# A change to a kernel

A Trainium2 kernel in raw Bass. Each change is traced through the code before it is run; then its result is given, and at the end why.

## The inputs

From the reference program:

~~~python
kernel_name = 'mk_gnn_resnorm_d4_gnn_r16_9bc49c'
~~~

The reference program's inputs, by name, type and shape:

~~~text
x: float32 [3125, 128]
src: int32 [50000]
dst: int32 [50000]
edge_attr_128: float32 [50000, 128]
edge_weight: float32 [50000]
L0_gnn_W1: float32 [128, 128]
L0_gnn_b1: float32 [128]
L0_gnn_W2: float32 [128, 128]
L0_gnn_b2: float32 [128]
L0_gnn_W3: float32 [128, 128]
L0_gnn_b3: float32 [128]
L1_gnn_weight_l: float32 [128, 128]
L1_gnn_weight_r: float32 [128, 128]
L1_gnn_att: float32 [1, 4, 32]
L1_gnn_bias: float32 [128]
L2_gnn_W_f: float32 [384, 128]
L2_gnn_b_f: float32 [128]
L2_gnn_W_s: float32 [384, 128]
L2_gnn_b_s: float32 [128]
L3_gnn_conv_W: float32 [10, 128, 128]
L3_gnn_conv_b: float32 [10, 128]
L3_gnn_ln_g: float32 [10, 128]
L3_gnn_ln_b: float32 [10, 128]
L3_gnn_res_W: float32 [128, 128]
L3_gnn_res_b: float32 [128]
L3_gnn_res_g: float32 [128]
L3_gnn_res_beta: float32 [128]
~~~

## The kernel

This version passes the check below. Parts that the changes do not touch are left out, as marked.

~~~python
import numpy as np
import concourse.bass as bass
from concourse import mybir
F32 = mybir.dt.float32
I32 = mybir.dt.int32
BF16 = mybir.dt.bfloat16
ALU = mybir.AluOpType
ACT = mybir.ActivationFunctionType
AX = mybir.AxisListType
N = 3125
E = 50000
D = 128
T = 125
NS = N // T
# ... lines 15 to 31 left out
        self.eng.wait_ge(self.sem, self.base + self.n)
class Semaphores:
    def __init__(self, nc):
        self.nc, self.taken, self.c, self.stages = nc, [], {}, 0
    def take(self, name):
        self.taken.append(self.nc.alloc_semaphore(name))
        return self.taken[-1]
    def begin(self, c):
        self.c = c
        self.stages += 1
        c["ticks"] = self.take(f"ticks_{self.stages}")
    def end(self):
        self.nc.clear_and_free_semaphores(self.taken)
        self.nc.all_engine_barrier()
        self.taken = []
        self.begin(self.c)
def dram_scratch(nc):
    return {
        "edges": nc.dram_tensor("edge_list", [E + 128, 4], F32).ap(),
        "adj": nc.dram_tensor("adjacency", [NSP, 128, NS, BW], F32).ap(),
        "dinv": nc.dram_tensor("dinv_row", [N], F32).ap(),
        "h_r": nc.dram_tensor("gat_source_rows", [N, D], F32).ap(),
# ... lines 54 to 59 stand in the diff
    s_c = c["sems"].take("constants_step")
    with nc.Block() as block:
        @block.gpsimd
        def _(pool):
            o = Order(pool, s_c)
            ramp_i = c["h_t"][:, 0:640].bitcast(I32)
            nc.gpsimd.iota(ramp_i, [[1, 640]], base=0, channel_multiplier=0)
            nc.gpsimd.iota(c["lane_i"][:, :], [[0, 1]], base=0, channel_multiplier=1)
            nc.gpsimd.memset(c["ones"][:, :], 1.0)
            nc.gpsimd.memset(c["ident"][:, :], 0.0)
            nc.gpsimd.memset(c["center_w"][:, :], -1.0 / D)
            o.link(nc.gpsimd.memset(c["mean_w"][:, :], 1.0 / D))
            o.link(nc.gpsimd.tensor_copy(c["ramp"][:, :], ramp_i))
            o.link(nc.gpsimd.tensor_copy(c["lane"][:, :], c["lane_i"][:, :]))
            o.link(nc.gpsimd.affine_select(out=c["ident"][:, :], in_=c["ident"][:, :], compare_op=ALU.not_equal,
                                           fill=1.0, base=0, pattern=[[-1, 128]], channel_multiplier=1))
            o.link(nc.gpsimd.affine_select(out=c["center_w"][:, :], in_=c["center_w"][:, :], compare_op=ALU.not_equal,
                                           fill=1.0 - 1.0 / D, base=0, pattern=[[-1, 128]], channel_multiplier=1))
GC = -(-NG // 128)
EL = 128 - G
NXQ = -(-NS // 4)
SUB = 3
BW = 450
GB = BW // G
NSP = -(-N // BW)
# ... lines 85 to 92 left out
def edge_lanes(nc, c, d, x_src, x_dst, x_w, x, columns):
    from contextlib import ExitStack
    with ExitStack() as ctx:
# ... lines 96 to 150 left out
        (s_ld, s_ls, s_lw, s_pad, s_el, s_st, s_ask, s_thr, s_self, s_mask, s_wp, s_v, s_bl, s_cn, s_sr, s_sz, s_ex, s_sm, s_of, s_sh, s_bg,
         s_lt, s_tab, s_p, s_lx, s_xt, s_xc) = (c["sems"].take("lanes_" + n) for n in names)
        s_row = [c["sems"].take(f"search_row_gathered_{k}") for k in range(GC)]
        s_gl = [c["sems"].take(f"lanes_gathered_{k}") for k in range(GC)]
        s_fix = c["sems"].take("lanes_made_local")
# ... lines 156 to 217 left out
        def _(pe):
# ... lines 219 to 233 left out
            pe.wait_ge(s_ex, 1)
# ... lines 235 to 250 left out
        def _(dve):
# ... lines 252 to 264 left out
            o.link(vec.tensor_tensor(node[:, 0, :, :], node[:, 1, :, :], own[:, 0, :].unsqueeze(2).to_broadcast([128, GC, G]), ALU.add))
# ... lines 266 to 290 left out
            vec.tensor_scalar(ind[:, :, :], ind[:, :, :], -1.0, None, ALU.is_equal).then_inc(s_bg, 1)
# ... lines 292 to 298 left out
            vec.tensor_tensor(extra[:, :], more[:, :], final[:, :], ALU.add).then_inc(s_ex, 1)
# ... lines 300 to 304 left out
            for k in range(GC):
                i = vec.tensor_scalar(begun[:, k, :], c["ramp"][:, 0:UO], base[:, k:k + 1], None, ALU.is_ge)
# ... lines 307 to 312 left out
def build_adjacency(nc, c, d, stage, ly):
    from contextlib import ExitStack
    with ExitStack() as ctx:
# ... lines 316 to 342 left out
        (s_p, s_oh, s_mm, s_ev, s_om, s_oo, s_omm, s_oc, s_od, s_blk, s_loc, s_dg, s_xs, s_xp, s_xl, s_xv,
         s_af, s_ao, s_d, s_v, s_in, s_rt, s_n, s_t, s_c) = (c["sems"].take("build_" + n) for n in names)
# ... lines 345 to 355 left out
        def _(pool):
# ... lines 357 to 365 left out
            for b in range(NSP):
                lo, hi = bounds(pool, b)
                with pool.Fori(lo, hi) as i:
# ... lines 369 to 371 left out
                    g.tensor_scalar(xohr[:, 0:T], c["ramp"][:, 0:T], more[:, 0:1], None, ALU.is_equal)
                    wait_alone(pool, c, s_loc, i + 1)
                    g.tensor_scalar(xcell[:, :], c["ramp"][:, 0:CELLS], local[:, 0:1], more[:, 2:3], ALU.is_equal, ALU.mult).then_inc(s_oo, 1)
        @block.vector
        def _(dve):
# ... lines 377 to 390 left out
            for n, (b, j, u) in enumerate(units):
# ... lines 392 to 394 left out
                if n not in byact:
                    vec.tensor_tensor(ohr[:, k, 0:m, 0:T], c["ramp"][:, 0:T].unsqueeze(1).to_broadcast([128, m, T]),
                                      tab[:, 0, g0:g0 + m].unsqueeze(2).to_broadcast([128, m, T]), ALU.is_equal)
                for q, g in enumerate(u):
                    i = vec.tensor_scalar(cell[:, k, q, :], c["ramp"][:, 0:CELLS], tab[:, 1, g:g + 1], tab[:, 2, g:g + 1], ALU.is_equal, ALU.mult)
                i.then_inc(s_oh, 1)
                if n == PLACED_AT:
# ... lines 402 to 404 left out
                    vec.tensor_scalar(steps[:, :], c["ramp"][0:1, 0:UO], float(EL), float(EL), ALU.mult, ALU.add).then_inc(s_xv, 1)
# ... lines 406 to 427 left out
        def _(pe):
# ... lines 429 to 441 left out
            for n, (b, j, u) in enumerate(units):
                pe.wait_ge(s_oh, n + 1)
# ... lines 444 to 468 left out
        def _(act):
            act.sem_inc(s_oc, 1)
            def onehots(n):
                b, j, u = units[n]
                k, m = n % RING, len(u)
                at = byact.index(n)
                if at >= 1:
                    act.wait_ge(s_ao, at)
                for q, g in enumerate(u):
                    i = nc.scalar.activation(far[:, q, :], c["ramp"][:, 0:T], ACT.Abs, bias=tab[:, 0, g:g + 1], scale=-1.0)
                i.then_inc(s_af, 1)
                act.wait_ge(s_af, at + 1)
                nc.scalar.activation(ohr[:, k, 0:m, 0:T], far[:, 0:m, :], ACT.Relu, bias=1.0, scale=-1.0).then_inc(s_ao, 1)
# ... lines 482 to 487 left out
            for n in range(EARLY):
                if n in byact:
                    onehots(n)
            for n, (b, j, u) in enumerate(units):
# ... lines 492 to 498 left out
                if n + EARLY in byact:
                    onehots(n + EARLY)
# ... lines 501 to 524 left out
def shared_tensors(nc):
    def sb(name, shape, dt=F32):
        return nc.alloc_sbuf_tensor(name, shape, dt)
    return {
        "sems": Semaphores(nc),
        "ramp": sb("ramp", [128, 640]),
        "lane_i": sb("lane_i", [128, 1], I32), "lane": sb("lane", [128, 1]),
        "ones": sb("ones", [128, 128]), "ident": sb("ident", [128, 128]), "mean_w": sb("mean_w", [128, 128]), "center_w": sb("center_w", [128, 128]),
        "pair_src": sb("pair_src", [128, KP], I32), "pair_dst": sb("pair_dst_local", [128, KP]),
# ... lines 534 to 555 left out
PQ = 4
KP = NU + NS - 1
KP += -KP % 32
NPB = KP // PQ
# ... lines 560 to 562 left out
class EdgePath:
    def __init__(self, nc, c, d, ctx, x_src, x_dst, room):
# ... lines 565 to 573 left out
        self.after = sb("pairs_up_to_tile", [NS - 1, 1])
# ... lines 575 to 588 left out
        (self.s_ls, self.s_ld, self.s_pad, self.s_rm, self.s_p, self.s_v, self.s_bl, self.s_cn, self.s_ps, self.s_gr, self.s_pk, self.s_sf, self.s_pr,
         self.s_pd, self.s_dl, self.s_tr, self.s_tc, self.s_st, self.s_sh, self.s_nb, self.s_bm, self.s_bt, self.s_bs, self.s_ba, self.s_bc, self.s_pt) = (
            c["sems"].take("path_" + n) for n in names)
        self.o = None
    def loads(self, act):
        cut, mid = 128 * 128 * (UTL - 1), 128 * (E // 128)
        act.wait_ge(self.s_pad, 1)
        for row, x, sem in ((self.dst_i, self.x_dst, self.s_ld), (self.src_i, self.x_src, self.s_ls)):
            act.dma_start(row[:, 0:UTL - 1, :], x[0:cut].rearrange("(t p e) -> p t e", p=128, e=128)).then_inc(sem, 16)
            act.dma_start(row[0:FULL, UTL - 1, :], x[cut:mid].rearrange("(p e) -> p e", e=128)).then_inc(sem, 16)
            act.dma_start(row[FULL:FULL + 1, UTL - 1, 0:LAST], x[mid:E].unsqueeze(0)).then_inc(sem, 16)
    def stores(self, act, n):
        if n == 9:
            act.wait_ge(self.s_tc, 1)
            act.dma_start(self.d["pair_dst"].rearrange("(a k) e -> k a e", a=4), self.dstt[:, :, :]).then_inc(self.s_st, 16)
# ... lines 604 to 626 left out
    def tensor(self, pe, n):
# ... lines 628 to 646 left out
        if n == 7:
            pe.wait_ge(self.s_dl, 2)
            for a in range(4):
                m = nc.tensor.transpose(ps[0:KC, 1, a * 128:(a + 1) * 128], c["pair_dst"][:, a * KC:(a + 1) * KC], c["ident"][:, :])
            m.then_inc(self.s_tr, 1)
            pe.wait_ge(self.s_sh, 1)
            for w, k in enumerate((2, 0)):
                nc.tensor.matmul(ps[:, k, 0:KP], self.step[:, w, :], c["pair_dst"][:, :], start=True, stop=False)
                o, i = ((1, KP), (0, KP - 1)) if w == 0 else ((0, KP - 1), (1, KP))
                m = nc.tensor.matmul(ps[:, k, o[0]:o[1]], self.edge[:, w, :], c["pair_dst"][:, i[0]:i[1]], start=False, stop=True)
# ... lines 657 to 671 left out
    def vector(self, dve, n):
        c, ps, vec, breaks = self.c, self.ps, self.nc.vector, self.breaks
# ... lines 674 to 682 left out
        if n == 2:
            dve.wait_ge(self.s_cn, 1)
            self.o.link(vec.scalar_tensor_tensor(self.after[:, :], c["lane"][0:NS - 1, 0:1], 1.0, ps[0:NS - 1, 0, 0:1], ALU.add, ALU.add))
            vec.tensor_scalar(self.passed[:, :], c["ramp"][0:NS - 1, 0:KP], self.after[:, 0:1], None, ALU.is_ge).then_inc(self.s_ps, 1)
        if n == 4:
            dve.wait_ge(self.s_gr, 1)
            self.o.link(vec.tensor_tensor(self.unit[:, :], c["ramp"][:, 0:KP], ps[:, 1, 0:KP], ALU.subtract))
            for t in range(UTL):
                i = vec.tensor_scalar(self.pick[:, t, :], self.unit[:, :], self.lanes[:, t:t + 1], None, ALU.is_equal)
# ... lines 692 to 696 left out
        if n == 6:
            dve.wait_ge(self.s_pd, 1)
            vec.tensor_tensor(c["pair_dst"][:, :], ps[:, 2, 0:KP], self.shift[:, :], ALU.subtract).then_inc(self.s_dl, 1)
            dve.wait_ge(self.s_pr, 1)
            vec.tensor_copy(c["pair_src"][:, :], ps[:, 0, 0:KP]).then_inc(self.s_dl, 1)
        if n == 8:
# ... lines 703 to 705 left out
            for w, k in enumerate((2, 0)):
                vec.tensor_tensor(self.differs[:, w, :], ps[:, k, 0:KP], c["pair_dst"][:, :], ALU.not_equal).then_inc(self.s_bm, 1)
# ... lines 708 to 727 left out
class Layers:
    def __init__(self, nc, c, ctx, tag, weights, vectors, norm, ring=None):
# ... lines 730 to 739 left out
        if ring is not None:
            self.take_weights()
            self.take()
    def take_weights(self):
        self.s_w = self.c["sems"].take(self.tag + "_weights_loaded")
    def take(self):
        self.s_a = [self.c["sems"].take(f"{self.tag}_adjacency_loaded_{k}") for k in range(2)]
    def make_ring(self, nc, ctx):
        sb, _ = scope(nc, ctx)
        self.ring = sb(self.tag + "_adjacency", [128, 2, NS, BW])
        self.take()
        self.s_first = [self.c["sems"].take(f"{self.tag}_first_adjacency_loaded_{k}") for k in range(FIRST_PARTS)]
# ... lines 752 to 754 left out
    def load_layer(self, eng, l):
        eng.dma_start(self.w[:, l, :], self.weights[l]).then_inc(self.s_w, 16)
        for r, v in enumerate(self.vectors):
            eng.dma_start(self.rows[r * self.L + l:r * self.L + l + 1, :], v[l].unsqueeze(0)).then_inc(self.s_w, 16)
# ... lines 759 to 772 left out
class NormTail:
    def __init__(self, nc, c, ctx, tag, other, work=None):
# ... lines 775 to 780 left out
        (self.s_t, self.s_c, self.s_sq, self.s_vr, self.s_ln, self.s_dv, self.s_o, self.s_e) = (c["sems"].take(f"{tag}_{n}") for n in (
# ... lines 782 to 794 left out
    def scalar(self, act, j):
# ... lines 796 to 804 left out
        self.nc.scalar.activation(sq, self.variance[:, 0:n], ACT.Ln, bias=self.eps[:, 0:1]).then_inc(self.s_ln, 1)
        act.wait_ge(self.s_ln, j + 1)
# ... lines 807 to 814 left out
class NormHead:
    def __init__(self, nc, c, tag):
        self.nc, self.c = nc, c
        (self.s_t, self.s_c, self.s_sq, self.s_vr, self.s_ln, self.s_dv, self.s_o) = (c["sems"].take(f"{tag}_{n}") for n in (
# ... lines 819 to 827 left out
    def tensor_variance(self, pe, j):
        n = SPANS[j][1]
        pe.wait_ge(self.s_sq, j + 1)
        if j >= 2:
            pe.wait_ge(self.s_ln, j - 1)
# ... lines 833 to 839 left out
    def scalar_deviation(self, act, j):
        sq = self.sq[j % 2][:, 0:SPANS[j][1]]
        act.wait_ge(self.s_vr, j + 1)
        self.nc.scalar.activation(sq, self.variance[j % 2][:, 0:SPANS[j][1]], ACT.Ln, bias=self.eps[:, 0:1]).then_inc(self.s_ln, 1)
        act.wait_ge(self.s_ln, j + 1)
# ... lines 845 to 854 left out
class NodesOut:
    def __init__(self, nc, c, ctx, norm, out):
# ... lines 857 to 859 left out
        self.s_t, self.s_c = (c["sems"].take("out_" + n) for n in ("tiles_turned", "tiles_copied"))
        self.s_st = [c["sems"].take(f"out_stored_{k}") for k in range(2)]
# ... lines 862 to 883 left out
class TablesTail:
    def __init__(self, nc, c, d, ctx, norm, weights, rows, room, path):
# ... lines 886 to 891 left out
        self.s_w, self.s_m, self.s_p, self.s_r, self.s_c = (c["sems"].take("gat_" + n) for n in (
            "weights_loaded", "tiles_multiplied", "parts_ready", "rest_ready", "sources_copied"))
        self.s_st = [c["sems"].take(f"gat_sources_stored_{k}") for k in range(2)]
    def use(self, ps):
        self.target, self.source = ps[0:T, 0, :, :], ps[0:T, 1, :, :]
    def load(self, eng):
        for k, w in enumerate(self.weights):
            eng.dma_start(self.w[:, k * D:(k + 1) * D], w).then_inc(self.s_w, 16)
    def tensor(self, pe, j):
        if j == 0:
            pe.wait_ge(self.s_w, 32)
# ... lines 903 to 933 left out
class Residual:
    FROM, EVERY = 8, 3
    def __init__(self, nc, c, ctx, l):
# ... lines 937 to 942 left out
        (self.s_y, self.s_sq, self.s_vr, self.s_ln, self.s_dv, self.s_nm, self.s_o, self.s_x) = (c["sems"].take("identity_" + n) for n in (
# ... lines 944 to 971 left out
    def scalar_deviation(self, act, n):
        k = self.at(n)
        if k is not None:
            sq = self.sq[:, 0:SPANS[k][1]]
            act.wait_ge(self.s_vr, k + 1)
            self.nc.scalar.activation(sq, self.variance[:, 0:SPANS[k][1]], ACT.Ln, bias=self.eps[:, 0:1]).then_inc(self.s_ln, 1)
            act.wait_ge(self.s_ln, k + 1)
# ... lines 979 to 997 left out
def gcn_layers(nc, c, d, ly, tail, path=None, branch=None, nodes=None, tables=None, head=None):
# ... lines 999 to 1001 left out
    with ExitStack() as ctx:
# ... lines 1003 to 1018 left out
        (s_hm, s_hs, s_bs, s_br, s_cs, s_vt, s_bm, s_vec, s_sq, s_vr, s_dv, s_nm, s_ln, s_out, s_e) = (
            c["sems"].take(f"{tag}_{n}") for n in names)
# ... lines 1021 to 1032 left out
        def _(sp):
            if tables is not None:
                sp.wait_ge(c["dinv_stored"], 16)
                sp.dma_start(c["dinv_b"][:, :], d["dinv"].unsqueeze(0).to_broadcast([128, N])).then_inc(c["dinv_loaded"], 16)
# ... lines 1037 to 1060 left out
        def _(pe):
            if head is None:
                pe.wait_ge(ly.s_w, ly.loads)
# ... lines 1064 to 1072 left out
            def multiply(l, b):
# ... lines 1074 to 1076 left out
                if m >= 2:
                    pe.wait_ge(s_hs, m - 1)
# ... lines 1079 to 1096 left out
            for n, (l, b, _, cols) in enumerate(blocks):
                if n >= 2:
                    pe.wait_ge(s_br, n - 1)
                for s in range(NS):
                    if b == 0:
                        for k in range(NSP):
                            if s == READY[k][0]:
                                pe.wait_ge(s_hs, l * NSP + k + 1)
# ... lines 1105 to 1145 left out
        def _(act):
# ... lines 1147 to 1159 left out
            for n, (l, b, c0, cols) in enumerate(blocks):
# ... lines 1161 to 1176 left out
                nc.scalar.activation(sq[:, 0:cols], mp[:, 1, 0:cols], ACT.Ln, bias=eps[:, 0:1]).then_inc(s_ln, 1)
                act.wait_ge(s_ln, n + 1)
# ... lines 1179 to 1185 left out
        def _(dve):
            vec = nc.vector
            vec.memset(eps[:, :], EPS).then_inc(s_e, 1)
            if head is None:
                dve.wait_ge(ly.s_w, ly.loads)
# ... lines 1191 to 1193 left out
            if norm:
# ... lines 1195 to 1198 left out
                vec.tensor_tensor(w[:, :, :], w[:, :, :], wm[:, 1, :].unsqueeze(2).to_broadcast([128, L, D]), ALU.subtract).then_inc(s_cs, 1)
# ... lines 1200 to 1204 left out
            def scale(l, b):
# ... lines 1206 to 1208 left out
                vec.tensor_tensor(h[l % 2][:, s0:s0 + k, :], hp[0:T, m % 2, 0:k, :],
                                  c["dinv_n"][:, s0:s0 + k].unsqueeze(2).to_broadcast([T, k, D]), ALU.mult).then_inc(s_hs, 1)
# ... lines 1211 to 1258 left out
PER_SB = SB // PQ
BEHIND = PER_SB + 6
BRIDGE_AT = 30
HOLD = BEHIND + 6
def attention(nc, c, d, att, rows, acc, meanwhile):
    from contextlib import ExitStack
    with ExitStack() as ctx:
# ... lines 1266 to 1281 left out
        oh = sb("att_node_onehot", [128, 4, PQ, T])
# ... lines 1283 to 1292 left out
        half = sb("segment_max_left", [NL, 128])
        top = sb("segment_max", [NL, 128])
        df = sb("score_less_max", [NL, 128])
        wt = sb("weights_by_lane", [NL, 128])
        fall = sb("max_change", [1, HEADS])
        drop = sb("max_change_guarded", [1, HEADS])
        keep = sb("carried_share", [1, HEADS])
        scale = sb("carried_scale", [T, HEADS])
        msg = sb("messages", [128, 2, PQ, HEADS, HW])
        p_z = pb("score_terms_psum", [128, 2, 512])
        p_s = pb("score_psum", [128, 2, 512])
        p_x = pb("lane_psum", [128, 512])
        p_w = pb("weight_psum", [128, 512])
        p_a = pb("pair_sum_psum", [128, 2, 512])
        p_T, p_r, p_c, p_k = p_x[0:NL, 0:128], p_x[0:1, 128:128 + 2 * NL], p_x[0:NL, 384:386], p_x[0:T, 388:388 + HEADS]
        names = ("inputs_loaded", "pool_step", "passes_ready", "att_ready", "first_spread", "first_ready", "sums_cleared", "onehot_t", "distance", "onehot",
                 "terms_sum", "terms_sloped", "terms", "scores", "scores_copied", "scores_turned", "max_so_far", "lane_max", "ends_turned", "ends_copied", "ends_run", "beside",
                 "change", "change_guarded", "side_turned", "side_copied", "left_max", "max", "less_max", "share", "share_spread", "scale",
                 "weights_by_lane", "weights", "weights_copied", "messages", "pair_sums", "rescaled", "node_sums")
        (s_in, s_p, s_ps, s_at, s_fs, s_fr, s_cl, s_oht, s_far, s_oh, s_z, s_lo, s_u, s_s, s_sc, s_T, s_up, s_lt, s_r, s_rc, s_rn, s_bd,
         s_fl, s_dp, s_c, s_cc, s_hf, s_tp, s_d, s_k, s_kk, s_sl, s_x, s_w, s_wc, s_msg, s_A, s_rs, s_O) = (c["sems"].take("att_" + n) for n in names)
        s_g = [c["sems"].take(f"att_sources_gathered_{k}") for k in range(HOLD)]
# ... lines 1315 to 1320 stand in the diff
            return s if r == 0 and 0 <= s < NSB else None
        @block.gpsimd
        def _(pool):
            o = Order(pool, s_p)
            g = nc.gpsimd
            o.link(g.memset(att_bd[:, :], 1.0))
            o.link(g.affine_select(out=att_bd[:, :], in_=att_bd[:, :], compare_op=ALU.is_ge, fill=0.0, base=0,
                                   pattern=[[-HF, HEADS]], channel_multiplier=1))
            o.link(g.affine_select(out=att_bd[:, :], in_=att_bd[:, :], compare_op=ALU.is_ge, fill=0.0, base=HF - 1,
                                   pattern=[[HF, HEADS]], channel_multiplier=-1))
            for b in range(NPB):
                if b >= HOLD:
                    pool.wait_ge(s_msg, b - HOLD + 1)
                for q in range(PQ):
                    pool.indirect_dma_start(xj[:, b % HOLD, q, :], None, d["h_r"],
                                            bass.IndirectOffsetOnAxis(ap=c["pair_src"][:, b * PQ + q:b * PQ + q + 1], axis=0)).then_inc(s_g[b % HOLD], 16)
            for b in range(NPB - HOLD, NPB):
                pool.wait_ge(s_g[b % HOLD], 16 * PQ * (b // HOLD + 1))
        @block.sync
        def _(sp):
            with nc.allow_non_contiguous_dma(reason="one value to a partition"):
                sp.dma_start(att_c[:, :], att.rearrange("o h f -> (h f) o")).then_inc(s_in, 16)
            for b in range(NPB):
                k, s = b % 4, b // PER_SB
                if b == BRIDGE_AT:
                    meanwhile(sp)
                if b % PER_SB == 0:
                    if s >= 3:
                        sp.wait_ge(s_d, s - 2)
                    for h in range(HEADS):
                        sp.dma_start(breaks[h * SB:(h + 1) * SB, s % 3, :, :], d["breaks"][:, s * SB:(s + 1) * SB, :].rearrange("w j e -> j w e")
                                     ).then_inc(s_bk[s % 3], 16)
                if b >= 4:
                    sp.wait_ge(s_oht, b - 3)
                sp.dma_start(dr[:, k, :], d["pair_dst"][b * PQ:(b + 1) * PQ, :].rearrange("k e -> (k e)").unsqueeze(0).to_broadcast([T, L])
# ... lines 1356 to 1367 stand in the diff
        def _(pe):
            def terms(b):
                tile = four(nc, pe, c["pair_tile"], b, NS - 1)
                pe.wait_ge(s_oht, b + 1)
                pe.wait_ge(s_g[b % HOLD], 16 * PQ * (b // HOLD + 1))
                if b >= 2:
                    pe.wait_ge(s_u, b - 1)
                for q in range(PQ):
                    o = p_z[:, b % 2, q * 128:(q + 1) * 128]
                    nc.tensor.matmul(o, xj[:, b % HOLD, q, :], c["ident"][:, :], start=True, stop=False, is_transpose=True)
                    for p in range(PARTS):
                        m = nc.tensor.matmul(o, rows[:, p, bass.ds(tile[q], 1), :].rearrange("r o f -> r (o f)"), oht[:, b % 4, q * 128:(q + 1) * 128],
                                             start=False, stop=p == PARTS - 1)
                m.then_inc(s_z, 1)
            def scores(b):
                s = b // PER_SB
                pe.wait_ge(s_u, b + 1)
                if s >= 2:
                    pe.wait_ge(s_sc, s - 1)
                for q in range(PQ):
                    j = b % PER_SB * PQ + q
                    m = nc.tensor.matmul(p_s[:, s % 2, j:NL:SB], u[:, b % 3, q * 128:(q + 1) * 128], att_bd[:, :], start=True, stop=True)
# ... lines 1390 to 1404 left out
            def weights(s):
# ... lines 1406 to 1411 left out
                nc.tensor.transpose(p_w[:, 0:NL], wt[:, :], c["ident"][0:NL, 0:NL]).then_inc(s_w, 1)
            def scatter(b):
                pe.wait_ge(s_msg, b + 1)
                pe.wait_ge(s_oh, b + 1)
                if b >= 1:
                    pe.wait_ge(s_O, PQ * b)
                for q in range(PQ):
                    m = nc.tensor.matmul(p_a[0:T, q // 2, (q % 2) * SW:(q % 2 + 1) * SW], oh[:, b % 4, q, :],
                                         msg[:, b % 2, q, :, :].rearrange("p h f -> p (h f)"), start=True, stop=True)
                m.then_inc(s_A, 1)
            nc.tensor.matmul(p_x[0:T, 0:NSB], c["ones"][0:1, 0:T], c["pair_dst"][0:1, 0:KP:SB], start=True, stop=True).then_inc(s_fs, 1)
            pe.wait_ge(s_at, 1)
            pe.wait_ge(s_fr, 2)
            for i in range(NPB + BEHIND + 1):
# ... lines 1426 to 1429 left out
                if 2 <= i <= NPB + 1:
# ... lines 1431 to 1433 left out
                if i > BEHIND:
                    scatter(i - BEHIND - 1)
                if at(i, 4) is not None:
                    weights(at(i, 4))
                if i < NPB:
                    terms(i)
        @block.scalar
        def _(act):
            nc.scalar.preload_act_table_set(LOG_EXP)
            def copy_weights(b):
                act.wait_ge(s_w, b // PER_SB + 1)
                if b >= 2:
                    act.wait_ge(s_A, b - 1)
                r = b % PER_SB * PQ
                nc.scalar.copy(msg[:, b % 2, :, :, HF:HW].rearrange("p q h o -> p q (h o)"), p_w[:, 0:NL].rearrange("p (h j) -> p j h", h=HEADS)[:, r:r + PQ, :]
                               ).then_inc(s_wc, 1)
            def onehots(b):
                if b >= 1:
                    act.wait_ge(s_oh, b)
                for q in range(PQ):
                    k = b * PQ + q
                    i = nc.scalar.activation(far[:, q, :], c["ramp"][:, 0:T], ACT.Abs, bias=c["pair_dst"][:, k:k + 1], scale=-1.0)
                i.then_inc(s_far, 1)
# ... lines 1457 to 1462 stand in the diff
                if b >= 2:
                    act.wait_ge(s_u, b - 1)
                nc.scalar.activation(low[:, b % 2, :], p_z[:, b % 2, :], ACT.Copy, scale=SLOPE).then_inc(s_lo, 1)
            def copy_scores(s):
                act.wait_ge(s_s, PER_SB * (s + 1))
                if s >= 1:
                    act.wait_ge(s_T, s)
                nc.scalar.copy(sc_e[:, :], p_s[:, s % 2, 0:NL]).then_inc(s_sc, 1)
            def copy_ends(s):
                act.wait_ge(s_r, s + 1)
                if s >= 1:
                    act.wait_ge(s_dp, s)
                    nc.scalar.copy(ends[:, 0, :, 0:1], run[:, (s - 1) % 2, 0:NE].rearrange("o (h j) -> o h j", h=HEADS)[:, :, SB:SB + 1])
                nc.scalar.copy(ends[:, 0, :, 1:SB + 1], p_r[:, 0:NL].rearrange("o (h j) -> o h j", h=HEADS))
                nc.scalar.copy(ends[:, 1, :, 0:SB], p_r[:, NL:2 * NL].rearrange("o (h j) -> o h j", h=HEADS)).then_inc(s_rc, 1)
            def share(s):
                act.wait_ge(s_dp, s + 1)
                if s >= 1:
                    act.wait_ge(s_kk, s)
                nc.scalar.activation(keep[:, :], drop[:, :], ACT.Exp).then_inc(s_k, 1)
            def exponents(s):
                act.wait_ge(s_d, s + 1)
                if s >= 1:
                    act.wait_ge(s_w, s)
                nc.scalar.activation(wt[:, :], df[:, :], ACT.Exp).then_inc(s_x, 1)
            nc.scalar.activation(acc[:, :, :, :].rearrange("r w s f -> r (w s f)"), c["ramp"][0:T, 0:1].to_broadcast([T, 2 * NS * SW]), ACT.Copy, scale=0.0
                                 ).then_inc(s_cl, 1)
            act.wait_ge(s_ps, 1)
            for i in range(NPB + BEHIND):
# ... lines 1492 to 1495 left out
                if i >= BEHIND:
                    copy_weights(i - BEHIND)
                if 1 <= i <= NPB:
# ... lines 1499 to 1503 left out
                if i >= BEHIND:
                    onehots(i - BEHIND)
        @block.vector
        def _(dve):
# ... lines 1508 to 1511 left out
            for w, o in ((0, 1), (1, 0)):
                i = vec.tensor_copy(passes[:, :, w, :, o:o + SB], c["lane_passes"][0:1, w, :].rearrange("o (s j) -> o s j", j=SB).unsqueeze(2).to_broadcast([1, NSB, HEADS, SB]))
# ... lines 1514 to 1516 left out
            vec.tensor_scalar(first[:, :], p_x[0:T, 0:NSB], c["lane"][0:T, 0:1], None, ALU.is_equal).then_inc(s_fr, 1)
# ... lines 1518 to 1522 left out
            def onehots_t(b):
# ... lines 1524 to 1526 left out
                if b >= 4:
                    dve.wait_ge(s_z, b - 3)
                    dve.wait_ge(s_os[b % 4], b // 4 * 16)
                vec.tensor_scalar(oht[:, b % 4, :], dr[:, b % 4, :], c["lane"][0:T, 0:1], 0.0, ALU.is_equal, ALU.add, accum_out=members[:, :]).then_inc(s_oht, 1)
# ... lines 1531 to 1573 left out
            def carried(s):
# ... lines 1575 to 1577 left out
                vec.scalar_tensor_tensor(scale[:, :], p_k, first[:, s:s + 1], others[:, s:s + 1].to_broadcast([T, HEADS]), ALU.mult, ALU.add).then_inc(s_sl, 1)
            def message(b):
                dve.wait_ge(s_wc, b + 1)
                vec.tensor_tensor(msg[:, b % 2, :, :, 0:HF], xj[:, b % HOLD, :, :].rearrange("p q (h f) -> p q h f", h=HEADS),
                                  msg[:, b % 2, :, :, HF:HW].to_broadcast([128, PQ, HEADS, HF]), ALU.mult).then_inc(s_msg, 1)
            def merge(b):
                tile = four(nc, dve, c["pair_tile"], b, NS - 1)
                s = b // PER_SB
                dve.wait_ge(s_A, b + 1)
                carries = b % PER_SB == 0 and b
                if carries:
                    dve.wait_ge(s_sl, s + 1)
                    dve.wait_ge(s_O, PQ * b)
                    for w in range(2):
                        heads = acc[:, w, bass.ds(tile[0], 1), :].rearrange("r o (h f) -> r (o h) f", h=HEADS)
                        vec.tensor_tensor(heads, heads, scale[:, :].unsqueeze(2).to_broadcast([T, HEADS, HW]), ALU.mult).then_inc(s_rs, 1)
                for q in range(PQ):
                    k = b * PQ + q
                    dve.wait_ge(s_O, k - 1) if k >= 2 else dve.wait_ge(s_cl, 1)
# ... lines 1597 to 1599 left out
                    vec.tensor_tensor(o, o, p_a[0:T, q // 2, (q % 2) * SW:(q % 2 + 1) * SW], ALU.add).then_inc(s_O, 1)
            onehots_t(0)
            for i in range(NPB + BEHIND + 1):
                if BEHIND <= i < NPB + BEHIND:
                    message(i - BEHIND)
                if 1 <= i <= NPB:
# ... lines 1606 to 1610 left out
                if i + 1 < NPB:
# ... lines 1612 to 1614 left out
                if i > BEHIND:
                    merge(i - BEHIND - 1)
                if at(i, 1) is not None:
                    lane_maxima(at(i, 1))
class Bridge:
    def __init__(self, nc, c, ctx):
# ... lines 1621 to 1624 left out
        self.s_w, self.s_n = (c["sems"].take("bridge_" + n) for n in ("weights_loaded", "weights_negated"))
    def load(self, eng, nc, w_f, w_s, b_f, b_s, att_bias):
        for t in range(2):
            eng.dma_start(self.w[:, t, 0:D], w_f[t * D:(t + 1) * D, :]).then_inc(self.s_w, 16)
            eng.dma_start(self.w[:, t, D:2 * D], w_s[t * D:(t + 1) * D, :]).then_inc(self.s_w, 16)
        eng.dma_start(self.bias[:, 0:D], b_f.unsqueeze(0).to_broadcast([T, D])).then_inc(self.s_w, 16)
        eng.dma_start(self.bias[:, D:2 * D], b_s.unsqueeze(0).to_broadcast([T, D])).then_inc(self.s_w, 16)
        with nc.allow_non_contiguous_dma(reason="one value to a partition"):
            eng.dma_start(self.att_bias[:, :], att_bias.unsqueeze(1)).then_inc(self.s_w, 16)
    LOADS = 16 * 7
GROUPS = [(s, min(4, NS - s)) for s in range(0, NS, 4)]
def bridge(nc, c, d, br, acc, rows):
    from contextlib import ExitStack
    with ExitStack() as ctx:
# ... lines 1639 to 1654 left out
        (s_e, s_sm, s_sg, s_si, s_y, s_tt, s_t, s_c, s_sq, s_vr, s_ln, s_dv, s_o, s_mt, s_ms, s_f, s_sc) = (c["sems"].take("bridge_" + n) for n in names)
        s_p = [c["sems"].take(f"bridge_part_{k}_ready") for k in range(PARTS)]
        s_r = [c["sems"].take(f"bridge_rest_{k}_ready") for k in range(PARTS - 1)]
        s_st = [c["sems"].take(f"bridge_sources_stored_{k}") for k in range(2)]
# ... lines 1659 to 1669 left out
        def _(pe):
# ... lines 1671 to 1684 left out
            def variance(g):
                cols = GROUPS[g][1] * T
                pe.wait_ge(s_sq, g + 1)
                if g >= 1:
                    pe.wait_ge(s_ln, g)
# ... lines 1690 to 1710 left out
        def _(act):
# ... lines 1712 to 1718 left out
            def deviation(g):
                cols = GROUPS[g][1] * T
                act.wait_ge(s_vr, g + 1)
                nc.scalar.activation(sq[:, g % 2, 0:cols], p_v[:, 0:cols], ACT.Ln, bias=eps[:, 0:1]).then_inc(s_ln, 1)
                act.wait_ge(s_ln, g + 1)
# ... lines 1724 to 1748 left out
        def _(dve):
            vec = nc.vector
            vec.memset(eps[:, :], EPS).then_inc(s_e, 1)
            def normed(g):
# ... lines 1753 to 1762 left out
                vec.tensor_tensor(y[:, g % 2, 0:n, :].rearrange("r s (h f) -> r (s h) f", h=HEADS), a[:, :, :, 0:HF].rearrange("r s h f -> r (s h) f"),
                                  inv[:, g % 2, 0:n, :].rearrange("r s h -> r (s h)").unsqueeze(2).to_broadcast([T, n * HEADS, HF]), ALU.mult).then_inc(s_y, 1)
# ... lines 1765 to 1775 left out
            def biased(g):
# ... lines 1777 to 1780 left out
                vec.tensor_tensor(full[:, g % 3, 0:n, :], p_m[:, 0, 0:n, :], br.bias[:, :].unsqueeze(1).to_broadcast([T, n, W]), ALU.add).then_inc(s_f, 1)
# ... lines 1782 to 1786 left out
            dve.wait_ge(br.s_w, br.LOADS)
# ... lines 1788 to 1798 left out
                if there(i - 3):
                    rest(0, i - 3)
                if there(i - 3):
                    rest(1, i - 3)
def gated_conv(nc, c, d, ea, w_f, w_s, rows, ly, room):
    from contextlib import ExitStack
    with ExitStack() as ctx:
        sb, pb = scope(nc, ctx)
        W = 2 * D
        we = sb("edge_weights", [128, W])
        near, wide = room
        xj = near[:, 0:4 * PQ * W].rearrange("p (k q f) -> p k q f", k=4, q=PQ)
        e_n = sb("edge_features", [128, 4, PQ, D])
        e_t = sb("edge_features_t", [128, 2, PQ * 128])
        oh = sb("gate_node_onehot", [128, 4, PQ, T])
        oht = sb("gate_node_onehot_t", [T, 6, PQ * 128], BF16)
        z = wide[:, N:N + 2 * PQ * W].rearrange("p (k q f) -> p k q f", k=2, q=PQ)
        lg = sb("gate_core_log", [128, 2, PQ, W])
        sp_ = sb("gate_core_softplus", [128, PQ, W])
        gt = sb("gate", [128, PQ, D])
        msg = sb("gate_messages", [128, 2, PQ, D])
        odd = wide[:, 0:N]
# ... lines 1821 to 1833 stand in the diff
            for b in range(NPB):
                if b >= 4:
                    pool.wait_ge(s_zr, b - 3)
                for q in range(PQ):
                    pool.indirect_dma_start(xj[:, b % 4, q, :], None, d["p_src"],
                                            bass.IndirectOffsetOnAxis(ap=c["pair_src"][:, b * PQ + q:b * PQ + q + 1], axis=0)).then_inc(s_g[b % 4], 16)
            for b in range(NPB - 4, NPB):
                pool.wait_ge(s_g[b % 4], 16 * PQ * (b // 4 + 1))
        @block.sync
        def _(sp):
            sp.dma_start(we[:, 0:D], w_f[2 * D:3 * D, :]).then_inc(s_w, 16)
            sp.dma_start(we[:, D:W], w_s[2 * D:3 * D, :]).then_inc(s_w, 16)
            for b in range(NPB):
                k = b % 4
                first = four(nc, sp, c["pair_edge"], b, E + EB - 128)
                if b >= 4:
                    sp.wait_ge(s_eT, b - 3)
                for q in range(PQ):
                    sp.dma_start(e_n[:, k, q, :], ea[bass.ds(first[q], 128), :]).then_inc(s_e[k], 16)
# ... lines 1853 to 1863 stand in the diff
        def _(pe):
            def transposes(b):
                pe.wait_ge(s_e[b % 4], 16 * PQ * (b // 4 + 1))
                if b >= 2:
                    pe.wait_ge(s_et, b - 1)
                for q in range(PQ):
                    m = nc.tensor.transpose(p_e[:, b % 2, q * 128:(q + 1) * 128], e_n[:, b % 4, q, :], c["ident"][:, :])
                m.then_inc(s_eT, 1)
            def core(b):
                tile = four(nc, pe, c["pair_tile"], b, NS - 1)
                pe.wait_ge(s_et, b + 1)
                pe.wait_ge(s_ot[b % 6], 16 * (b // 6 + 1))
                if b >= 2:
                    pe.wait_ge(s_zr, b - 1)
                for q in range(PQ):
                    o = p_z[:, b % 2, q // 2, (q % 2) * W:(q % 2 + 1) * W]
                    nc.tensor.matmul(o, e_t[:, b % 2, q * 128:(q + 1) * 128], we[:, :], start=True, stop=False)
                    for p in range(PARTS):
                        m = nc.tensor.matmul(o, oht[:, b % 6, q * 128:(q + 1) * 128], rows[:, p, bass.ds(tile[q], 1), :].rearrange("r o f -> r (o f)"),
                                             start=False, stop=p == PARTS - 1)
# ... lines 1884 to 1890 stand in the diff
                    m = nc.tensor.matmul(p_a[:, b % 2, q * T:(q + 1) * T], msg[:, b % 2, q, :], oh[:, b % 4, q, :], start=True, stop=True)
                m.then_inc(s_A, 1)
            pe.wait_ge(s_wn, 1)
            transposes(0)
            transposes(1)
            core(0)
            transposes(2)
            for b in range(NPB + 2):
                if b + 1 < NPB:
                    core(b + 1)
                if b + 3 < NPB:
                    transposes(b + 3)
                if b >= 2:
                    scatter(b - 2)
        @block.scalar
        def _(act):
            nc.scalar.preload_act_table_set(LOG_EXP)
            def copy_edges(b):
                act.wait_ge(s_eT, b + 1)
                if b >= 2:
                    act.wait_ge(s_z, b - 1)
                nc.scalar.copy(e_t[:, b % 2, :], p_e[:, b % 2, :]).then_inc(s_et, 1)
            def gate(b):
                act.wait_ge(s_sp, b + 1)
                if b >= 1:
                    act.wait_ge(s_msg, b)
                nc.scalar.activation(gt[:, :, :], sp_[:, :, 0:D], ACT.Exp, scale=-1.0).then_inc(s_gt, 1)
            copy_edges(0)
            copy_edges(1)
            nc.scalar.activation(c["h_t"][:, :], c["ramp"][:, 0:1].to_broadcast([128, N]), ACT.Copy, scale=0.0)
            nc.scalar.activation(odd[:, :], c["ramp"][:, 0:1].to_broadcast([128, N]), ACT.Copy, scale=0.0).then_inc(s_cl, 1)
            for b in range(NPB):
                act.wait_ge(s_zr, b + 1)
                if b >= 2:
                    act.wait_ge(s_sp, b - 1)
                nc.scalar.activation(lg[:, b % 2, :, :], z[:, b % 2, :, :], ACT.Abs).then_inc(s_ab, 1)
                act.wait_ge(s_ab, b + 1)
                nc.scalar.activation(lg[:, b % 2, :, :], lg[:, b % 2, :, :], ACT.Exp, scale=-1.0).then_inc(s_ex, 1)
                if b + 2 < NPB:
                    copy_edges(b + 2)
                if b >= 1:
                    gate(b - 1)
                act.wait_ge(s_ex, b + 1)
                nc.scalar.activation(lg[:, b % 2, :, :], lg[:, b % 2, :, :], ACT.Ln, bias=1.0).then_inc(s_ln, 1)
            gate(NPB - 1)
        @block.vector
        def _(dve):
# ... lines 1938 to 1948 stand in the diff
                if b >= 2:
                    dve.wait_ge(s_sp, b - 1)
                vec.tensor_tensor(z[:, b % 2, :, :], p_z[:, b % 2, :, :].rearrange("p a (b f) -> p (a b) f", b=2), xj[:, b % 4, :, :], ALU.add).then_inc(s_zr, 1)
            def softplus(b):
                dve.wait_ge(s_ln, b + 1)
                if b >= 1:
                    dve.wait_ge(s_msg, b)
                vec.scalar_tensor_tensor(sp_[:, :, :], z[:, b % 2, :, :], 0.0, lg[:, b % 2, :, :], ALU.max, ALU.add).then_inc(s_sp, 1)
            def message(b):
                dve.wait_ge(s_gt, b + 1)
                if b >= 2:
                    dve.wait_ge(s_A, b - 1)
                vec.tensor_tensor(msg[:, b % 2, :, :], gt[:, :, :], sp_[:, :, D:W], ALU.mult).then_inc(s_msg, 1)
            def merge(b):
                node = four(nc, dve, c["pair_node"], b, N - T)
                dve.wait_ge(s_A, b + 1)
                for q in range(PQ):
                    k = b * PQ + q
                    dve.wait_ge(s_O, k - 1) if k >= 2 else dve.wait_ge(s_cl, 1)
                    o = (odd if q % 2 else c["h_t"])[:, bass.ds(node[q], T)]
                    vec.tensor_tensor(o, o, p_a[:, b % 2, q * T:(q + 1) * T], ALU.add).then_inc(s_O, 1)
                for j, (c0, n) in enumerate(SPANS):
                    if DONE[j] == b:
                        dve.wait_ge(s_O, PQ * (b + 1))
# ... lines 1973 to 1985 stand in the diff
                    add(b + 1)
                if b >= 3:
                    merge(b - 3)
def graph_network(nc, a, out):
    from contextlib import ExitStack
    c = shared_tensors(nc)
    c["sems"].begin(c)
    d = dram_scratch(nc)
    constants(nc, c)
    c["adj_stored"] = [c["sems"].take(f"adjacency_columns_stored_{k}") for k in range(2)]
    c["dinv_loaded"], c["dinv_stored"] = c["sems"].take("dinv_loaded"), c["sems"].take("dinv_stored")
    L = a["L3_gnn_conv_W"].shape[0]
    deep = {n: [a["L3_gnn_" + n][l] for l in range(L)] for n in ("conv_W", "conv_b", "ln_g", "ln_b")}
    layers, middle = ExitStack(), ExitStack()
    lz = Layers(nc, c, layers, "deep", deep["conv_W"] + [a["L3_gnn_res_W"]], [deep["conv_b"] + [a["L3_gnn_res_b"]], deep["ln_g"] + [a["L3_gnn_res_g"]],
                                                                              deep["ln_b"] + [a["L3_gnn_res_beta"]]], True)
    near = middle.enter_context(nc.sbuf_tensor("near_room", [128, PARTS * NS * D // 2], F32))
    rows = near[0:T, :].bitcast(BF16).rearrange("r (p s f) -> r p s f", p=PARTS, s=NS)
    with ExitStack() as held:
        sb, _ = scope(nc, held)
        columns = sb("adjacency_columns", [128, 2, NS, BW])
# ... lines 2007 to 2024 left out
    c["sems"].end()
    wf, ws = a["L2_gnn_W_f"], a["L2_gnn_W_s"]
    with middle:
# ... lines 2028 to 2035 left out
        c["sems"].end()
        lz.take_weights()
        gated_conv(nc, c, d, a["edge_attr_128"], wf, ws, target, lz, (near, wide))
    c["sems"].end()
# ... lines 2040 to 2047 left out
def kernel(**inputs):
# ... lines 2049 to 2054 left out
    for name in _INS:
# ... lines 2056 to 2061 left out
        args[name] = nc.dram_tensor(f"in_{name}_dram", a.shape, _mybir.dt.from_np(a.dtype), kind="ExternalInput").ap()
    out = nc.dram_tensor("out_dram", (N, D), F32, kind="ExternalOutput").ap()
# ... lines 2064 to 2066 left out
~~~

## The check

Each version is built for the chip and then run in the instruction-level simulator with its race detector on. The run must end, and the outputs must be finite and agree with the reference within bounds. A version can fail by a data race, a semaphore race, a deadlock, NaN or inf, wrong values, a read of memory that it has not written, or a refusal by the build. The simulator fills memory that was never written with NaN and refuses most reads of bytes that still belong to an earlier tile.

## Change 1, to the kernel above

~~~diff
--- before.py
+++ after.py
@@ -54,6 +54,7 @@
         "pair_dst": nc.dram_tensor("pair_dst_rows", [KP, 128], BF16).ap(),
         "breaks": nc.dram_tensor("segment_break_rows", [4, KP, 128], BF16).ap(),
         "p_src": nc.dram_tensor("gate_source_rows", [N, 2 * D], F32).ap(),
+        "onehot": nc.dram_tensor("pair_onehots", [NPB, 128, PQ, T], F32).ap(),
         "onehot_t": nc.dram_tensor("pair_onehots_t", [NPB, T, PQ * 128], BF16).ap(),
     }
 def constants(nc, c):
@@ -1315,6 +1316,7 @@
         s_dr = [c["sems"].take(f"att_node_rows_loaded_{k}") for k in range(4)]
         s_bk = [c["sems"].take(f"att_breaks_loaded_{k}") for k in range(3)]
         s_os = [c["sems"].take(f"att_node_onehot_t_stored_{k}") for k in range(4)]
+        s_hs = [c["sems"].take(f"att_node_onehot_stored_{k}") for k in range(4)]
         block = ctx.enter_context(nc.Block())
         def at(i, t):
             s, r = divmod(i - PER_SB - 1 - t, PER_SB)
@@ -1356,12 +1358,20 @@
                              ).then_inc(s_dr[k], 16)
                 if b >= 4:
                     sp.dma_start(d["onehot_t"][b - 4], oht[:, k, :]).then_inc(s_os[k], 16)
+                if b >= BEHIND + 4:
+                    a = b - BEHIND - 4
+                    sp.wait_ge(s_oh, a + 1)
+                    sp.dma_start(d["onehot"][a], oh[:, a % 4, :, :]).then_inc(s_hs[a % 4], 16)
             for b in range(NPB - 4, NPB):
                 sp.wait_ge(s_dr[b % 4], 16 * (b // 4 + 1))
                 sp.wait_ge(s_oht, b + 1)
                 sp.dma_start(d["onehot_t"][b], oht[:, b % 4, :]).then_inc(s_os[b % 4], 16)
+            for b in range(NPB - BEHIND - 4, NPB):
+                sp.wait_ge(s_oh, b + 1)
+                sp.dma_start(d["onehot"][b], oh[:, b % 4, :, :]).then_inc(s_hs[b % 4], 16)
             for k in range(4):
                 sp.wait_ge(s_os[k], 16 * len(range(k, NPB, 4)))
+                sp.wait_ge(s_hs[k], 16 * len(range(k, NPB, 4)))
             for s in range(NSB - 3, NSB):
                 sp.wait_ge(s_bk[s % 3], 16 * HEADS * (s // 3 + 1))
         @block.tensor
@@ -1457,6 +1467,7 @@
                 act.wait_ge(s_far, b + 1)
                 if b >= 4:
                     act.wait_ge(s_A, b - 3)
+                    act.wait_ge(s_hs[b % 4], b // 4 * 16)
                 nc.scalar.activation(oh[:, b % 4, :, :], far[:, :, :], ACT.Relu, bias=1.0, scale=-1.0).then_inc(s_oh, 1)
             def sloped(b):
                 act.wait_ge(s_z, b + 1)
@@ -1821,13 +1832,14 @@
         p_e = pb("edge_t_psum", [128, 2, PQ * 128])
         p_z = pb("gate_core_psum", [128, 2, 2, 512])
         p_a = pb("gate_sum_psum", [128, 2, 512])
-        names = ("weights_loaded", "weights_negated", "sums_cleared", "onehot", "edge_t", "edge_t_copied",
+        names = ("weights_loaded", "weights_negated", "sums_cleared", "edge_t", "edge_t_copied",
                  "core_sum", "core_sum_read", "core_abs", "core_exp", "log", "softplus", "gate", "messages", "pair_sums", "node_sums", "columns_summed")
-        (s_w, s_wn, s_cl, s_oh, s_eT, s_et, s_z, s_zr, s_ab, s_ex, s_ln, s_sp, s_gt, s_msg, s_A, s_O, s_fin) = (
+        (s_w, s_wn, s_cl, s_eT, s_et, s_z, s_zr, s_ab, s_ex, s_ln, s_sp, s_gt, s_msg, s_A, s_O, s_fin) = (
             c["sems"].take("gate_" + n) for n in names)
         s_g = [c["sems"].take(f"gate_sources_gathered_{k}") for k in range(4)]
         s_e = [c["sems"].take(f"gate_edges_loaded_{k}") for k in range(4)]
         s_ot = [c["sems"].take(f"gate_node_onehot_t_loaded_{k}") for k in range(6)]
+        s_ol = [c["sems"].take(f"gate_node_onehot_loaded_{k}") for k in range(4)]
         block = ctx.enter_context(nc.Block())
         @block.gpsimd
         def _(pool):
@@ -1853,11 +1865,18 @@
                 if b >= 6:
                     sp.wait_ge(s_z, b - 5)
                 sp.dma_start(oht[:, b % 6, :], d["onehot_t"][b]).then_inc(s_ot[b % 6], 16)
+                if b >= 4:
+                    sp.wait_ge(s_A, b - 3)
+                sp.dma_start(oh[:, k, :, :], d["onehot"][b]).then_inc(s_ol[k], 16)
                 if 0 <= b - LAYERS_AT < ly.L:
                     ly.load_layer(sp, b - LAYERS_AT)
             sp.wait_ge(ly.s_w, ly.loads)
+            for b in (NPB - 2, NPB - 1):
+                sp.wait_ge(s_A, b - 3)
+                sp.dma_start(oh[:, b % 4, :, :], d["onehot"][b]).then_inc(s_ol[b % 4], 16)
             for b in range(NPB - 4, NPB):
                 sp.wait_ge(s_e[b % 4], 16 * PQ * (b // 4 + 1))
+                sp.wait_ge(s_ol[b % 4], 16 * (b // 4 + 1))
             for b in range(NPB - 6, NPB):
                 sp.wait_ge(s_ot[b % 6], 16 * (b // 6 + 1))
         @block.tensor
@@ -1884,7 +1903,7 @@
                 m.then_inc(s_z, 1)
             def scatter(b):
                 pe.wait_ge(s_msg, b + 1)
-                pe.wait_ge(s_oh, b + 1)
+                pe.wait_ge(s_ol[b % 4], 16 * (b // 4 + 1))
                 if b >= 2:
                     pe.wait_ge(s_O, PQ * (b - 1))
                 for q in range(PQ):
@@ -1938,11 +1957,6 @@
             vec = nc.vector
             dve.wait_ge(s_w, 32)
             vec.tensor_scalar(we[:, 0:D], we[:, 0:D], -1.0, None, ALU.mult).then_inc(s_wn, 1)
-            def onehots(b):
-                if b >= 4:
-                    dve.wait_ge(s_A, b - 3)
-                vec.tensor_tensor(oh[:, b % 4, :, :], c["ramp"][:, 0:T].unsqueeze(1).to_broadcast([128, PQ, T]),
-                                  c["pair_dst"][:, b * PQ:(b + 1) * PQ].unsqueeze(2).to_broadcast([128, PQ, T]), ALU.is_equal).then_inc(s_oh, 1)
             def add(b):
                 dve.wait_ge(s_z, b + 1)
                 dve.wait_ge(s_g[b % 4], 16 * PQ * (b // 4 + 1))
@@ -1973,13 +1987,10 @@
                         cols = slice(c0, c0 + n)
                         vec.tensor_tensor(c["h_t"][:, cols], c["h_t"][:, cols], odd[:, cols], ALU.add).then_inc(s_fin, 1)
                         dve.wait_ge(s_fin, j + 1)
-            onehots(0)
             add(0)
             for b in range(NPB + 3):
                 if 1 <= b <= NPB:
                     softplus(b - 1)
-                if b + 1 < NPB:
-                    onehots(b + 1)
                 if 1 <= b <= NPB:
                     message(b - 1)
                 if b + 1 < NPB:
~~~

### Trace

1. The diff, in order.
 - `dram_scratch`: new F32 tensor `onehot` [NPB, 128, PQ, T].
 - `attention`: new semaphores `s_hs[0..3]`.
 - `attention`, SP: stores `oh[:, a % 4]` to `d["onehot"][a]` with a = b - BEHIND - 4, then a tail of BEHIND + 4 stores, then final waits on `s_hs`.
 - `attention`, ACT: `onehots` also waits on `s_hs[b % 4]`.
 - `gated_conv`, names: `s_oh` removed, `s_ol[0..3]` added.
 - `gated_conv`, SP: load of `oh[:, k]` inside the loop, two further loads after it, final waits.
 - `gated_conv`, PE: `scatter` waits on `s_ol`.
 - `gated_conv`, DVE: `onehots` and its calls removed.

2. Who writes `d["onehot"]`? In attention the loop covers a = 0 .. NPB-BEHIND-5 and the tail covers NPB-BEHIND-4 .. NPB-1, so every row is written once. Source `oh[:, a % 4, :, :]` is [128, PQ, T] F32, declared by `oh = sb("att_node_onehot", [128, 4, PQ, T])`; the DRAM row has the same shape and type. No cast is asked of an HWDGE queue. Shapes agree.

3. Can ACT overwrite a slot of attention's `oh` before it is stored? `onehots(4)` waits `s_hs[0] >= 16`, which is store 0 complete; `onehots(8)` waits 32, stores 0 and 4. In general slot k has received b // 4 stores before b. Store a+4 is issued only after `sp.wait_ge(s_oh, a + 5)`, and `onehots(a+4)` itself waited for store a, so only one store per slot is in flight. The Trainium skill's DMA page warns about two DMAs in flight sharing one semaphore; here there are never two. The PE's read of the same slot is a read beside a read. The wait on `s_hs` closes it.

4. Does that pair of waits form a cycle? Store a sits in SP trip b = a + BEHIND + 4 and needs `s_oh` = a + 1, produced in ACT trip i = a + BEHIND = b - 4. `onehots(a + 4)` sits in ACT trip b. SP trip b therefore waits for ACT work four trips older, and the `dr` load of trip b stands before that wait. PE and DVE need `dr` up to about b - 3 to serve ACT trip b - 4, and those loads came in earlier SP trips. In the tail the `oht` stores need `s_oht` up to NPB, which depends only on `dr` and on `s_os` stores already issued. No cycle shows in the printed lines. The end waits, `16 * len(range(k, NPB, 4))`, match one store per b and precede the block's end.

5. Now `gated_conv`, SP. Trip b runs, in order:
 - `if b >= 4: sp.wait_ge(s_eT, b - 3)`, then four `e_n[:, k, q, :]` loads, each +16 on `s_e[k]`;
 - `if b >= 6: sp.wait_ge(s_z, b - 5)`, then the `oht` load;
 - new: `if b >= 4: sp.wait_ge(s_A, b - 3)`, then `oh[:, k]`.
 The new wait stands in front of the edge loads of trip b + 1. Those loads feed the PE's `transposes`. Does the PE reach `scatter` early enough to raise `s_A`?

6. PE order by hand. Before its loop: `transposes(0)`, `transposes(1)`, `core(0)`, `transposes(2)`.
 - b=0: `core(1)`, `transposes(3)`.
 - b=1: `core(2)`, `transposes(4)`.
 - b=2: `core(3)`, `transposes(5)`, `scatter(0)`.
 `s_A` first becomes 1 at `scatter(0)`, behind `transposes(5)`.
 `transposes(5)` begins with `pe.wait_ge(s_e[5 % 4], 16 * PQ * (5 // 4 + 1))`, which is `s_e[1] >= 128`.

7. SP by hand. Trips 0 to 3 have no waits: `s_e[0..3]` each reach 64, and `oh` slots 0 to 3 are loaded. Trip 4: `s_eT >= 1` is met by `transposes(0)`; e loads bring `s_e[0]` to 128; `oht` for 4 has no wait; then `s_A >= 1`. Trip 5, which would bring `s_e[1]` from 64 to 128, lies behind this wait on the same queue.

8. The cycle: SP trip 4 waits for `s_A >= 1`; only `scatter(0)` gives it; the PE must first pass `transposes(5)`, which waits for `s_e[1] >= 128`; only SP trip 5 gives that. Could another queue supply `s_e[1]`? The printed `s_e` increments are in SP alone. Could the PE skip ahead? MATMULs stay in program order, and `pe.wait_ge` holds the PE's own instruction stream. NPB exceeds BRIDGE_AT = 30, since SP calls `meanwhile` at that trip, so `transposes(5)` certainly exists. Neither wait can be met on any schedule.

9. Would the other engines stop earlier on something else? `core(3)` needs `s_et` 4, from `copy_edges(3)` on ACT in its trip 1, and `s_zr` 2; both follow from batches already loaded. ACT and DVE stall later, downstream of the PE.

10. The two loads after the loop: the loop already loads every b from 0 to NPB-1, and `for b in (NPB - 2, NPB - 1)` loads the last two again after only `s_A >= b - 3`. `scatter(b)` may be reading that slot, and its threshold 16 * (b // 4 + 1) could be met by increments of either DMA. That is a data race and a semaphore race, but it lies past SP trip 4 and is never reached.

11. Removed waits: DVE `onehots` carried `s_A >= b - 3` for the `oh` slot; SP now carries the same threshold. `s_oh` has no reader left in the printed part of `gated_conv`. `s_ol` at `scatter(0)` needs 16, supplied by trip 0.

12. Forecast: the attention half is ordered by `s_oh` and `s_hs`. In `gated_conv` the stop at SP trip 4 against `transposes(5)` is certain and comes first, ahead of the double loads at the end. The run is expected to hang.

Verdict before the run: it deadlocks (chance of passing: 2 in 100).

### Result

The version deadlocked.

~~~text
DeadlockException: Deadlock detected!
simulate(): machine quiescent with 5 timeline(s) still parked — deadlock:
  Core 0: PE waits for SP, SP waits for PE.
  The program has branches, so an instruction said to be still to come may never run.
  Core 0: PE is stuck at I-43434 (EventSemaphore, just before kernel.py:1889): gate_edges_loaded_1 (Sem123) is 64 and must be >= 128. SP I-36734 (DMACopy, kernel.py:1864) would add 16, but comes 11 instructions after I-36691, where SP is stuck; 99 more instructions would add to it.
  Core 0: SP is stuck at I-36691 (DMACopy, kernel.py:1870): gate_pair_sums (Sem115) is 0 and must be >= 1. PE I-43444 (Matmult, kernel.py:1910) would add 1, but comes 9 instructions after I-43434, where PE is stuck; 103 more instructions would add to it.
  Core 0: ACT is stuck at I-57601 (EventSemaphore, just before kernel.py:1931): gate_edge_t (Sem105) is 5 and must be >= 6. PE I-43438 (Matmult, kernel.py:1889) would add 1, but comes 4 instructions after I-43434, where PE is stuck; 98 more instructions would add to it.
  Core 0: PL is stuck at I-35141 (RegisterMove, just before kernel.py:1850): gate_core_sum_read (Sem108) is 4 and must be >= 5. DVE I-58941 (TensorTensor, kernel.py:1965) would add 1, but comes 3 instructions after I-58936, where DVE is stuck; 99 more instructions would add to it.
  Core 0: DVE is stuck at I-58936 (EventSemaphore, just before kernel.py:1975): gate_gate (Sem113) is 2 and must be >= 3. ACT I-57605 (Activation, kernel.py:1936) would add 1, but comes 3 instructions after I-57601, where ACT is stuck; 101 more instructions would add to it.
~~~

## Trying a fix

Steps 7 and 8 found this: SP stops at `gate_pair_sums` 0 of 1, PE at `gate_edges_loaded_1` 64 of 128. The `oh` loads need a two-trip lag, keeping `scatter`'s slot guard; this also gives the tail of step 10 two rows not yet loaded.

~~~diff
--- before.py
+++ after.py
@@ -1866,7 +1866,8 @@
                     sp.wait_ge(s_z, b - 5)
                 sp.dma_start(oht[:, b % 6, :], d["onehot_t"][b]).then_inc(s_ot[b % 6], 16)
-                if b >= 4:
-                    sp.wait_ge(s_A, b - 3)
-                sp.dma_start(oh[:, k, :, :], d["onehot"][b]).then_inc(s_ol[k], 16)
+                if b >= 6:
+                    sp.wait_ge(s_A, b - 5)
+                if b >= 2:
+                    sp.dma_start(oh[:, (b - 2) % 4, :, :], d["onehot"][b - 2]).then_inc(s_ol[(b - 2) % 4], 16)
                 if 0 <= b - LAYERS_AT < ly.L:
                     ly.load_layer(sp, b - LAYERS_AT)
~~~

SP trip b now waits for `scatter(b - 6)`, which follows `transposes(b - 1)` and `core(b - 3)`; both use loads of earlier trips. The loop loads rows 0 to NPB-3 and the tail the last two, so each count in `s_ol` matches one load per row. Each load still follows the last read of its slot. The remaining risk is a hidden fault in left-out lines, which looks small because the attention half already ran through. Chance of passing: 93 in 100.

The patched version passed the check.

The run confirms that the two-trip lag removes the deadlock; the patched version was not run on a chip. It cures the fault: the `oh` loads stay on SP, and `s_A` still guards each slot. Row b is now issued two trips later. The try says that the loads need a two-trip lag, but for the deadlock alone one trip would do: SP trip b would then wait for `scatter(b - 5)`, which stands behind `transposes(b)` and `core(b - 2)`, and the loads for both are issued before that wait. The second trip of lag is what fits the two loads after the loop. The attention stores and waits were never tested apart from the `gated_conv` hunk.

## Why change 1 failed

The rule comes from the code: each engine passes its waits in program order, so work that SP waits for must not need a load that SP issues later. Before the change the slot guard stood on the DVE queue, in `onehots`, where it held back no edge load on SP.

A chip would hang too. The Trainium skill's DMA page says a DMA's semaphore wait happens on the issuing sequencer before dispatch, so trip 5 cannot overtake it.

The trace in hindsight. The forecast before the first run was right. Step 8 decided it, on the orders laid out in steps 6 and 7. One reason in step 4 is false: `onehots_t(b)` does not depend only on `dr` and the `s_os` stores, since from b = 4 it also runs `dve.wait_ge(s_z, b - 3)`, and it likely stands behind earlier `message` and `merge` calls on the DVE, though its call in the loop is left out. Its finding of no cycle in `attention` still held. Step 8's inference that NPB exceeds 30 is borne out: one named `s_A` increment plus 103 more gives 104. Step 9's view that ACT and DVE stall downstream is confirmed; Pool stalls there too. Step 10's second fault, loading batches NPB - 2 and NPB - 1 twice, was not reached. The patched version lacks it: its loop ends at batch NPB - 3 and the two later loads supply the rest once. The attention half got through in the failing run, and its stores stand unchanged in the patched version.

To carry over. When a load that waits for slot reuse joins an in-order issuing queue, find which later loads of that queue the awaited work itself needs. Compare the trip distances on both engines, including any prefetch lead such as `transposes(b + 3)` before `scatter(b - 2)`.
